# A change to a kernel

A Trainium2 kernel in Tile. Each change is traced through the code before it is run; then its result is given, and at the end why.

## The inputs

From the reference program:

~~~python
kernel_name = 'mk_sandwich_d1_jaxref_r8_cf1b76'
~~~

The reference program's inputs, by name, type and shape:

~~~text
L0_attn_x: float32 [16, 256, 256]
L0_attn_W_Q: float32 [16, 256, 128]
L0_attn_W_K: float32 [16, 256, 128]
L0_attn_W_V: float32 [16, 256, 128]
L0_attn_W_O: float32 [16, 128, 256]
L0_attn_b_Q: float32 [16, 128]
L0_attn_b_K: float32 [16, 128]
L0_attn_b_V: float32 [16, 128]
L0_attn_b_O: float32 [256]
L0_ffn_gate_W_packed: int32 [2048, 128]
L0_ffn_gate_scales: float32 [2048, 8]
L0_ffn_up_W_packed: int32 [2048, 128]
L0_ffn_up_scales: float32 [2048, 8]
L0_ffn_down_W_packed: int32 [256, 1024]
L0_ffn_down_scales: float32 [256, 64]
~~~

## The kernel

This version passes the check below.

~~~python
import math
from collections import deque
from contextlib import ExitStack
import concourse.bass as bass
import concourse.tile as tile
from concourse import mybir
from concourse._compat import with_exitstack
from concourse.masks import make_identity
F32 = mybir.dt.float32
F32R = mybir.dt.float32r
I32 = mybir.dt.int32
BF16 = mybir.dt.bfloat16
AF = mybir.ActivationFunctionType
ALU = mybir.AluOpType
B, S, D, H, E, FF = 16, 256, 256, 16, 128, 2048
P = 128
NT = B * S
TB = 512
NBLK = NT // TB
NG = 8
BIG = 1.0e30
EPS = 1e-5
@with_exitstack
def kernel_body(
    ctx: ExitStack,
    tc: tile.TileContext,
    x: bass.AP,
    wq: bass.AP,
    wk: bass.AP,
    wv: bass.AP,
    wo: bass.AP,
    bq: bass.AP,
    bk: bass.AP,
    bv: bass.AP,
    bo: bass.AP,
    gp: bass.AP,
    gs: bass.AP,
    up: bass.AP,
    us: bass.AP,
    dp: bass.AP,
    ds: bass.AP,
    out: bass.AP,
):
    nc = tc.nc
    qscale = -1.0 / math.sqrt(E)
    const = ctx.enter_context(tc.tile_pool(name="const", bufs=1))
    wp = ctx.enter_context(tc.tile_pool(name="w", bufs=2))
    work = ctx.enter_context(tc.tile_pool(name="work", bufs=2))
    small = ctx.enter_context(tc.tile_pool(name="small", bufs=3))
    dram = ctx.enter_context(tc.tile_pool(name="dram", bufs=1, space=bass.MemoryType.DRAM))
    ps = ctx.enter_context(tc.tile_pool(name="ps", bufs=1, space=bass.MemoryType.PSUM))
    def f(ap):
        return ap.bitcast(F32)
    ident = const.tile([P, P], F32, name="ident")
    make_identity(nc, ident)
    mask = const.tile([P, 2 * P], F32, name="mask")
    nc.gpsimd.memset(mask, 0.0)
    nc.gpsimd.affine_select(
        out=mask[:, P:], in_=mask[:, P:], pattern=[[-1, P]],
        compare_op=ALU.is_ge, fill=BIG, base=0, channel_multiplier=1,
    )
    mhalf = const.tile([P, 4], F32, name="mhalf")
    nc.gpsimd.memset(mhalf, -0.5)
    bqk = const.tile([P, 3, H], F32, name="bqk")
    bqs = const.tile([P, H], F32, name="bqs")
    boT = const.tile([P, 2], F32, name="boT")
    x1d = dram.tile([NT, D], F32, name="x1d")
    XT = {}
    ready = set()
    queue = [None]
    def dma(dst, src):
        if queue[0] is None:
            queue[0] = nc.sync.dma_start(dst, src).ins
            return
        with tc.issue_after(queue[0]):
            queue[0] = nc.sync.dma_start(dst, src).ins
    last = {}
    def run(op, dst, *args, **kw):
        with ExitStack() as behind:
            for m in last.values():
                behind.enter_context(tc.issue_after(m))
            ins = op(dst, *args, **kw)
        last[ins.ins.engine] = ins.ins
        return ins
    V_, G_, A_, N_ = "vgan"
    urgent, behind, splits, idle, made = deque(), deque(), deque(), deque(), deque()
    now = [0]
    late = deque()
    def step(jobs, kinds=None):
        while jobs:
            job, at, kind = jobs[0]
            if kinds and (at > now[0] or kind not in kinds + N_):
                return False
            try:
                to = next(job)
                jobs[0][1:] = (now[0] + to[1], to[0]) if isinstance(to, tuple) else (now[0] + 1, to)
            except StopIteration:
                jobs.popleft()
            if not kinds or kind != N_:
                return True
        return False
    def add(jobs, job, kind):
        jobs.append([job, 0, kind])
    def overdue(time):
        while late and late[0][0] <= time:
            _, do, args = late.popleft()
            do(*args)
    def slot(kinds, *lanes):
        now[0] += 1
        overdue(now[0])
        for jobs in lanes or (splits, urgent, behind, made, idle):
            if step(jobs, kinds):
                return
    def finish(jobs):
        while jobs:
            step(jobs)
            overdue(now[0] + 4)
    def await_(found, key, jobs):
        while key not in found:
            step(jobs)
    def half(t, b, hf):
        r = b * TB + hf * S
        return t[r : r + S, :].rearrange("(t p) d -> p t d", p=P)
    def ln_stats(srcs):
        n = len(srcs)
        st = small.tile([P, 4, 6], F32, tag="st", name="st")
        mv = small.tile([P, 4, 2], F32, tag="mv", name="mv")
        rs = small.tile([P, 4], F32, tag="rs", name="rs")
        for t in range(n):
            run(nc.vector.bn_stats, st[:, t, :], srcs[t])
            if t % 2:
                yield V_
        for t in range(n):
            run(nc.vector.bn_aggr, mv[:, t, :], st[:, t, :])
        run(nc.vector.tensor_scalar, rs[:, :n], mv[:, :n, 1], EPS, None, ALU.add)
        yield G_
        run(nc.gpsimd.tensor_tensor, rs[:, :n], rs[:, :n], mhalf[:, :n], ALU.pow)
        return mv, rs
    def pairs_of_h(ap, out):
        return ap.rearrange("p (two h) -> p two h" if out else "p (h two) -> p two h", two=2)
    def ln_apply(dst, src, mv, rs, t):
        run(nc.gpsimd.tensor_scalar, dst, src, mv[:, t, 0:1], rs[:, t : t + 1], ALU.subtract, ALU.mult)
    def ln_shift(mv, rs, n):
        nb = small.tile([P, 4], F32, tag="nb", name="nb")
        run(nc.vector.scalar_tensor_tensor, nb[:, :n], mv[:, :n, 0], -1.0, rs[:, :n], ALU.mult, ALU.mult)
        return nb
    def ln_apply_act(dst, src, nb, rs, t):
        run(nc.scalar.activation, dst, src, AF.Identity, bias=nb[:, t : t + 1], scale=rs[:, t : t + 1])
    def x_load(src, b, hf, tag=None):
        if tag:
            xs = work.tile([P, 3, D], F32, tag=tag, name="xs")[:, 0:2]
        else:
            xs = work.tile([P, 2, D], F32, tag="xs", name="xs", bufs=4)
        dma(xs, half(src, b, hf))
        return xs
    def wide(name):
        return work.tile([P, 4, D], F32, tag="wide", name=name, bufs=4)
    def spread(hop, tr):
        to = hop.rearrange("(k j) a n -> a j k n", k=4)
        for a in range(4):
            dma(to[a], tr[32 * a : 32 * (a + 1)])
    def turn_tokens(hop, xn):
        tr = wide("xtr").rearrange("p a b -> p (a b)").rearrange("p (k m i) -> p k m i", k=4, m=8)
        for kt in range(2):
            run(
                nc.vector.transpose,
                tr[:, :, 4 * kt : 4 * kt + 4, :].rearrange("p k t i -> p t k i"),
                xn[:, :, kt * P : (kt + 1) * P].rearrange("p t (k j) -> p t k j", k=4),
            )
            yield (V_, 1) if kt == 0 else (N_, 2)
        spread(hop, tr.rearrange("p k m i -> p k (m i)"))
    def split_tokens(key, hop):
        xr = wide("xr")
        dma(xr, hop)
        yield A_, 8
        xr = xr.rearrange("p a (m i) -> p m a i", m=8)
        xt = work.tile([P, 2, 2, TB], F32R, tag="xT", name="xT", bufs=4)
        for kt in range(2):
            src = xr[:, 4 * kt : 4 * kt + 4]
            hi, lo = (xt[:, h, kt, :].rearrange("p (t a i) -> p t a i", t=4, a=4) for h in range(2))
            run(nc.scalar.copy, hi, src)
            run(nc.gpsimd.tensor_tensor, lo, src, f(hi), ALU.subtract)
            if kt == 0:
                yield A_
        XT[key] = xt
        ready.add(key)
    def ln1(b):
        xs = [x_load(x, b, hf) for hf in range(2)]
        yield V_, 7
        mv, rs = yield from ln_stats([xs[hf][:, t, :] for hf in range(2) for t in range(2)])
        xn = wide("xn")
        for t in range(4):
            yield G_
            ln_apply(xn[:, t, :], xs[t // 2][:, t % 2, :], mv, rs, t)
        yield V_
        hop = dram.tile([P, 4, 2 * P], F32, tag="xhop", name="xhop", bufs=2)
        yield from turn_tokens(hop, xn)
        yield N_, 5
        yield from split_tokens((1, b), hop)
    def first_tokens():
        xs = [x_load(x, 0, hf) for hf in range(2)]
        yield V_
        stats = []
        for hf in range(2):
            stats.append((yield from ln_stats([xs[hf][:, t, :] for t in range(2)])))
        w_split(0, "k")
        xn = wide("xn")
        nb = ln_shift(*stats[1], 2)
        for t in range(2):
            mv, rs = stats[0]
            run(
                nc.vector.tensor_scalar,
                xn[:, t, :], xs[0][:, t, :], mv[:, t, 0:1], rs[:, t : t + 1], ALU.subtract, ALU.mult,
            )
        for t in range(2):
            ln_apply_act(xn[:, 2 + t, :], xs[1][:, t, :], nb, stats[1][1], t)
        w_split(0, "q")
        xt = XT[1, 0] = work.tile([P, 2, 2, TB], F32R, tag="xT", name="xT", bufs=4)
        for hf in range(2):
            tp = ps.tile([P, 2, S], F32, tag=("pk", "pq")[hf], name="tpx")
            for kt in range(2):
                for t in range(2):
                    run(
                        nc.tensor.transpose,
                        tp[:, kt, t * P : (t + 1) * P], xn[:, 2 * hf + t, kt * P : (kt + 1) * P], ident,
                    )
            cols = slice(hf * S, (hf + 1) * S)
            hi, lo = xt[:, 0, :, cols], xt[:, 1, :, cols]
            run(nc.scalar.copy, hi, tp)
            run(nc.vector.tensor_tensor, lo, tp, f(hi), ALU.subtract)
        ready.add((1, 0))
    W = {}
    RAW = {}
    WD = {}
    def w_raw(g, n):
        src = {"q": wq, "k": wk, "v": wv, "o": wo}[n]
        raw = work.tile([P, 512], F32, tag="raw", name=f"raw{n}", bufs=6)
        dma(raw, src[g])
        RAW[g, n] = raw
    def w_tile(n):
        return wp.tile([P, 2, 1024 if n == "v" else 512], F32R, tag=f"w{n}", name=f"w{n}", bufs=2)
    def w_view(w):
        return w.rearrange("p s (k c) -> p s k c", k=2)
    HALF = {}
    def w_split(p, n):
        raw = RAW.pop((p, n)).rearrange("p (k c) -> p k c", k=2)
        key, done = p, True
        if n == "v":
            key, done = p // 2, p % 2
            w = HALF.pop(key) if done else w_tile(n)
            if not done:
                HALF[key] = w
            wv_ = w_view(w)[:, :, :, (p % 2) * 256 : (p % 2 + 1) * 256]
        else:
            w = w_tile(n)
            wv_ = w_view(w)
        c = qscale if n == "q" else 1.0
        run(nc.scalar.activation, wv_[:, 0], raw, AF.Copy, scale=c)
        if n in "vo":
            run(nc.gpsimd.tensor_tensor, wv_[:, 1], raw, f(wv_[:, 0]), ALU.subtract)
        else:
            run(nc.vector.scalar_tensor_tensor, wv_[:, 1], raw, c, f(wv_[:, 0]), ALU.mult, ALU.subtract)
        ahead = p + (2 if n == "v" else 1)
        if ahead < NG:
            w_raw(ahead, n)
        if done:
            W[key, n] = w_view(w)
            late.append((now[0] + 4, w_keep, (key, n, w)))
    def w_keep(key, n, w):
        WD[key, n] = dram.tile(list(w.shape), F32, name=f"w{n}{key}")
        dma(WD[key, n], f(w))
    def split(p, n):
        w_split(p, n)
        yield from ()
    def w_get(p, n):
        if p < NG:
            add(splits, split(p, n), A_ if n in "vo" else V_)
        elif p < len(pairs):
            overdue(now[0] + 4)
            if n == "v":
                key, part = p // 2, p % 2
                w = HALF.pop(key) if part else w_tile(n)
                HALF[key] = w
                dma(f(w[:, part]), WD[key % (NG // 2), n][:, part])
                if part:
                    W[key, n] = w_view(HALF.pop(key))
            else:
                w = w_tile(n)
                dma(f(w), WD[p % NG, n])
                W[p, n] = w_view(w)
    MOVING_LAST = ((0, 0), (1, 0), (0, 1))
    STATIONARY_LAST = ((0, 0), (0, 1), (1, 0))
    def mm3(o, terms, passes=STATIONARY_LAST, start=True, stop=True, shared=False):
        todo = [(lhs(a), rhs(c)) for lhs, rhs in terms for a, c in passes]
        for i, (lhs, rhs) in enumerate(todo):
            run(
                nc.tensor.matmul, o, lhs, rhs, start=start and i == 0, stop=stop and i == len(todo) - 1, skip_group_check=shared
            )
    units = [(b, g, j) for b in range(NBLK) for g in range(NG) for j in range(2)]
    N = len(units)
    pairs = [(b, g) for b in range(NBLK) for g in range(NG)]
    Q, K, V, PR, TR, HOP, PT, PH, Z, PO = {}, {}, {}, {}, {}, {}, {}, {}, {}, {}
    after = deque()
    def st_qk(i):
        b, g, j = units[i]
        h = 2 * g + j
        await_(ready, (1, b), urgent)
        await_(W, (i // 2, "k"), splits)
        await_(W, (i // 2, "q"), splits)
        xt = XT[1, b]
        wk_, wq_ = W[i // 2, "k"], W[i // 2, "q"]
        cols = slice(j * E, (j + 1) * E)
        pk = ps.tile([P, TB], F32, tag="pk", name="pk")
        mm3(pk, [(lambda a, kt=kt: wk_[:, a, kt, cols], lambda c, kt=kt: xt[:, c, kt, :]) for kt in range(2)], MOVING_LAST)
        kh = work.tile([P, TB], F32R, tag="kh", name="kh")
        kl = work.tile([P, TB], F32R, tag="kl", name="kl")
        kr = work.tile([P, 2, P], F32, tag="kr", name="kr")
        bias = bqk[:, 1, h : h + 1]
        run(nc.scalar.activation, kh, pk, AF.Identity, bias=bias)
        run(nc.scalar.activation, kr, pk.rearrange("p (a c) -> p a c", a=2)[:, :, 0:P], AF.Identity, bias=bias)
        run(nc.vector.scalar_tensor_tensor, kl, pk, bias, f(kh), ALU.add, ALU.subtract)
        K[i] = (kh, kl, kr)
        pq = ps.tile([P, TB], F32, tag="pq", name="pq")
        mm3(pq, [(lambda a, kt=kt: wq_[:, a, kt, cols], lambda c, kt=kt: xt[:, c, kt, :]) for kt in range(2)], MOVING_LAST)
        qh = work.tile([P, 2, P], F32R, tag="qh", name="qh")
        ql = work.tile([P, 2, P], F32R, tag="ql", name="ql")
        qr = work.tile([P, 2, P], F32, tag="qr", name="qr")
        bias = bqs[:, h : h + 1]
        pq2 = pq.rearrange("p (a c) -> p a c", a=2)
        run(nc.scalar.activation, qh, pq2[:, :, P:], AF.Identity, bias=bias)
        run(nc.scalar.activation, qr, pq2[:, :, 0:P], AF.Identity, bias=bias)
        run(nc.vector.scalar_tensor_tensor, ql, pq2[:, :, P:], bias, f(qh), ALU.add, ALU.subtract)
        Q[i] = (qh, ql, qr)
    def st_v(k):
        w, (hf, bi) = k // 4, divmod(k % 4, 2)
        await_(W, (w, "v"), splits)
        xt, wt = XT[1, w // (NG // 2)], W[w, "v"]
        pv = ps.tile([P, 4 * E], F32, tag="pv", name="pv")
        tok = slice(bi * S + hf * P, bi * S + hf * P + P)
        mm3(pv, [(lambda a, kt=kt: xt[:, a, kt, tok], lambda c, kt=kt: wt[:, c, kt, :]) for kt in range(2)])
        if hf == 0:
            if bi == 0:
                V[w] = [
                    work.tile([P, 2, 4 * E], t, tag=n, name=n) for t, n in ((F32R, "vh"), (F32R, "vl"), (F32, "vr"))
                ]
            vh, vl, _ = V[w]
            run(nc.scalar.copy, vh[:, bi], pv)
            after.append((nc.vector.tensor_tensor, vl[:, bi], pv, f(vh[:, bi]), ALU.subtract))
        else:
            run(nc.scalar.copy, V[w][2][:, bi], pv)
    def st_s(u):
        qh, ql, qr = Q.pop(u)
        kh, kl, kr = K.pop(u)
        pr = work.tile([P, 3, 2, P], F32, tag="pr", name="pr")
        mn = small.tile([P, 2, 2], F32, tag="mn", name="mn")
        sm = small.tile([P, 2, 2], F32, tag="sm", name="sm")
        rc = small.tile([P, 2, 2], F32, tag="rc", name="rc")
        parts = ((0, slice(0, 1)), (1, slice(1, 3)))
        scb = []
        for bi in range(2):
            sc = ps.tile([P, 3 * P], F32, tag="sc", name="sc", bufs=2)
            ks = slice(bi * S, (bi + 1) * S)
            run(nc.tensor.matmul, sc[:, 0:P], qr[:, bi, :], kr[:, bi, :], start=True, stop=True)
            mm3(sc[:, P:], [(lambda a: (qh, ql)[a][:, bi, :], lambda c: (kh, kl)[c][:, ks])])
            for q, cs in ((0, slice(0, P)), (1, slice(P, 3 * P))):
                run(
                    nc.vector.tensor_tensor_reduce,
                    sc[:, cs], sc[:, cs], mask[:, 2 * P - (cs.stop - cs.start) :], scale=1.0, scalar=3.0e38,
                    op0=ALU.add, op1=ALU.min, accum_out=mn[:, bi, q : q + 1],
                )
            scb.append(sc.rearrange("p (a c) -> p a c", a=3))
        while after:
            run(*after.popleft())
        for bi in range(2):
            for q, cs in parts:
                run(
                    nc.scalar.activation, pr[:, cs, bi, :], scb[bi][:, cs, :], AF.Exp,
                    bias=mn[:, bi, q : q + 1], scale=-1.0, accum_out=sm[:, bi, q : q + 1],
                )
            if bi:
                slot(V_, splits, idle, urgent, behind)
            run(nc.vector.reciprocal, rc[:, bi, :], sm[:, bi, :])
            for q, cs in parts:
                run(
                    nc.gpsimd.tensor_scalar, pr[:, cs, bi, :], pr[:, cs, bi, :], rc[:, bi, q : q + 1], 1.0,
                    ALU.mult, ALU.mult,
                )
        PR[u] = pr
    def st_t(u):
        pr = PR.pop(u)
        tr = work.tile([P, 4, 6, 32], F32, tag="tr", name="tr")
        run(
                nc.vector.transpose,
                tr.rearrange("p k m i -> p m k i"), pr.rearrange("p c b (k j) -> p (c b) k j", k=4)
            )
        TR[u] = tr
    def st_w(u):
        HOP[u] = dram.tile([P, 4, 6 * 32], F32, tag="hop", name="hop", bufs=4)
        spread(HOP[u], TR.pop(u).rearrange("p k m i -> p k (m i)"))
    def st_b(u):
        pt = work.tile([P, 4, 6, 32], F32, tag="pt", name="pt")
        dma(pt.rearrange("p a m i -> p a (m i)"), HOP.pop(u))
        PT[u] = pt
    def st_p(u):
        pt = PT.pop(u).rearrange("p a m i -> p m a i")
        ph = work.tile([P, 2, 2, P], F32R, tag="ph", name="ph")
        pl = work.tile([P, 2, 2, P], F32R, tag="pl", name="pl")
        four = [t.rearrange("p c b (a i) -> p (c b) a i", a=4) for t in (ph, pl)]
        run(nc.scalar.copy, four[0], pt[:, 0:4])
        run(nc.gpsimd.tensor_tensor, four[1], pt[:, 0:4], f(four[0]), ALU.subtract)
        PH[u] = (ph, pl, pt)
    def st_z(u):
        b, g, j = units[u]
        ph, pl, pt = PH.pop(u)
        vh, vl, vr = V[u // 4]
        e = slice(u % 4 * E, (u % 4 + 1) * E)
        pz = ps.tile([P, TB], F32, tag="pz", name="pz")
        for bi in range(2):
            o = pz[:, bi * S : (bi + 1) * S]
            mm3(o, [(lambda a: (vh, vl)[a][:, bi, e], lambda c: (ph, pl)[c][:, :, bi, :])], MOVING_LAST, stop=False)
            run(nc.tensor.matmul, o[:, P:], vr[:, bi, e], pt[:, 4 + bi], start=False, stop=True)
        zh = work.tile([P, TB], F32R, tag="zh", name="zh", bufs=3)
        zl = work.tile([P, TB], F32R, tag="zl", name="zl", bufs=3)
        bias = bqk[:, 2, 2 * g + j : 2 * g + j + 1]
        run(nc.scalar.activation, zh, pz, AF.Identity, bias=bias)
        run(nc.vector.scalar_tensor_tensor, zl, pz, bias, f(zh), ALU.add, ALU.subtract)
        Z[u] = (zh, zl)
    def st_o(p, dh):
        b, g = pairs[p]
        await_(W, (p, "o"), splits)
        w = W[p, "o"]
        z = [Z[2 * p + j] for j in range(2)]
        if g == 0:
            PO[b, dh] = ps.tile([P, TB], F32, tag=f"po{dh}", name="po")
        po = PO[b, dh]
        cols = slice(dh * P, (dh + 1) * P)
        mm3(
            po, [(lambda a, j=j: w[:, a, j, cols], lambda c, j=j: z[j][c]) for j in range(2)], MOVING_LAST,
            start=g == 0, stop=g == NG - 1, shared=True,
        )
        if g == NG - 1:
            if dh == 0:
                PO[b] = wide("oT").rearrange("p a b -> p (a b)").rearrange("p (h n) -> p h n", h=2)
            run(nc.scalar.activation, PO[b][:, dh], po, AF.Identity, bias=boT[:, dh : dh + 1])
            if dh == 1:
                add(behind, mid(b, PO.pop(b)), V_)
    def back_tile():
        return wide("oback").rearrange("p a b -> p (a b)").rearrange("p (a h t j) -> p a h t j", a=4, h=2, t=4)
    def back(tr, dh, src):
        return run(
            nc.vector.transpose, tr[:, :, dh].rearrange("p a t j -> p t a j"),
            src.rearrange("p (t a j) -> p t a j", t=4, a=4),
        )
    def back_load(tr):
        hop = dram.tile([P, 4, 2 * P], F32, tag="ohop", name="ohop", bufs=2)
        spread(hop, tr.rearrange("p a h t j -> p a (h t j)"))
        yield N_, 5
        o = wide("o")
        dma(o, hop)
        o = o.rearrange("p k (h t j) -> p t h k j", h=2, t=4)
        return [o[:, t] for t in range(4)]
    def cols4(ap):
        return ap.rearrange("p (h k j) -> p h k j", h=2, k=4)
    HOP2 = {}
    def mid(b, oT):
        tr = back_tile()
        back(tr, 0, oT[:, 0])
        yield V_
        back(tr, 1, oT[:, 1])
        yield N_, 2
        o = yield from back_load(tr)
        xs = [x_load(x, b, hf) for hf in range(2)]
        yield V_, 8
        xt = [xs[t // 2][:, t % 2, :] for t in range(4)]
        mv, rs = yield from ln_stats(o)
        att = wide("att")
        for t in range(4):
            yield G_
            ln_apply(cols4(att[:, t, :]), o[t], mv, rs, t)
        for hf in range(2):
            yield G_
            run(nc.gpsimd.tensor_tensor, xs[hf], xs[hf], att[:, 2 * hf : 2 * hf + 2, :], ALU.add)
        yield V_
        mv, rs = yield from ln_stats(xt)
        for hf in range(2):
            dma(half(x1d, b, hf), xs[hf])
        xn = wide("xn")
        for t in range(4):
            yield G_
            ln_apply(pairs_of_h(xn[:, t, :], True), pairs_of_h(xt[t], False), mv, rs, t)
        yield V_
        HOP2[b] = dram.tile([P, 4, 2 * P], F32, name=f"xhop{b}")
        yield from turn_tokens(HOP2[b], xn)
        ready.add((0, b))
    FW = {}
    FD = {}
    FSRC = {"g": (gp, gs), "u": (up, us), "d": (dp, ds)}
    LD = {}
    def f_load(g, n):
        psrc, ssrc = FSRC[n]
        ld = work.tile([P, 2, 256], F32, tag="raw", name="ld", bufs=6)
        pk, sc = ld[:, 0, :].bitcast(I32), ld[:, 1, :]
        dma(pk, psrc[g])
        dma(sc, ssrc[g].unsqueeze(1).to_broadcast([8, 16, 256]))
        LD[g, n] = pk, sc
    def f_make(g, n, then):
        pk, sc = LD.pop((g, n))
        def small_tile(dtype, name):
            return work.tile([P, 2, 256], dtype, tag="code", name=name, bufs=4)
        c = work.tile([P, 2, 256], I32, tag="raw", name="codes", bufs=6)
        sg, t, v = small_tile(BF16, "sg"), small_tile(BF16, "t"), small_tile(BF16, "v")
        run(nc.vector.tensor_scalar, c[:, 0, :], pk, 15, None, ALU.bitwise_and)
        run(nc.vector.tensor_scalar, c[:, 1, :], pk, 4, 15, ALU.arith_shift_right, ALU.bitwise_and)
        yield V_
        if then:
            f_load(*then)
        run(nc.vector.tensor_scalar, sg, c, 8.0, -2.0, ALU.is_ge, ALU.mult)
        yield V_
        run(nc.vector.tensor_scalar, c, c, 7, None, ALU.bitwise_and)
        yield V_
        run(nc.vector.tensor_scalar, t, c, 2.0, 8.0, ALU.mult, ALU.subtract)
        yield V_
        run(nc.vector.scalar_tensor_tensor, v, c, 0.5, t, ALU.mult, ALU.max)
        yield V_
        run(nc.vector.scalar_tensor_tensor, v, c, 2.0, v, ALU.subtract, ALU.max)
        yield V_
        run(nc.vector.scalar_tensor_tensor, v, sg, 1.0, v, ALU.add, ALU.mult)
        add(made, f_scale(g, n, v, sc), G_)
    def f_scale(g, n, v, sc):
        scb = sc.unsqueeze(1).to_broadcast([P, 2, 256])
        if n == "d":
            full = work.tile([P, 2, 256], F32, tag="raw", name="full", bufs=6)
            w = f_tile(n)
            run(nc.gpsimd.tensor_tensor, full, v, scb, ALU.mult)
            yield A_
            run(nc.scalar.copy, w[:, 0], full)
            run(nc.gpsimd.tensor_tensor, w[:, 1], full, f(w[:, 0]), ALU.subtract)
        else:
            full = work.tile([P, 8, P], F32, tag="eight", name="full", bufs=1)
            run(nc.gpsimd.tensor_tensor, full[:, 0:4].rearrange("p (k c) n -> p k (c n)", k=2), v, scb, ALU.mult)
            w = f_tile("u")
            yield A_
            run(nc.scalar.copy, w[:, 0, 0:4], full[:, 0:4])
            run(nc.gpsimd.tensor_tensor, w[:, 1, 0:4], full[:, 0:4], f(w[:, 0, 0:4]), ALU.subtract)
            yield G_
            a11, a21, a12, a22, s1, s2, s3, s4 = (full[:, m] for m in range(8))
            for o, l, r, op in (
                (s1, a21, a22, ALU.add), (s2, s1, a11, ALU.subtract), (s3, a11, a21, ALU.subtract),
                (s4, a12, s2, ALU.subtract),
            ):
                run(nc.gpsimd.tensor_tensor, o, l, r, op)
            yield A_
            run(nc.scalar.copy, w[:, 0, 4:8], full[:, 4:8])
            run(nc.gpsimd.tensor_tensor, w[:, 1, 4:8], full[:, 4:8], f(w[:, 0, 4:8]), ALU.subtract)
        late.append((now[0] + 4, f_keep, (g, n, w)))
    def f_tile(n):
        if n == "d":
            return wp.tile([P, 2, 2, 256], F32R, tag="fd", name="wd", bufs=2)
        if n == "g":
            return wp.tile([P, 2, 1024], F32R, tag="wv", name="wg", bufs=2).rearrange("p s (m c) -> p s m c", m=8)
        return wp.tile([P, 2, 8, P], F32R, tag="fs", name="wu", bufs=2)
    def f_keep(g, n, w):
        FD[g, n] = dram.tile(list(w.shape), F32, name=f"f{n}{g}")
        dma(FD[g, n], f(w))
    def f_get(k, n):
        sb, g = divmod(k, NG)
        if sb < NSB:
            while (g, n) not in FD:
                step(made if made else idle)
                overdue(now[0] + 4)
            w = f_tile(n)
            dma(f(w), FD[g, n])
            FW[k, n] = w
    NSB = NBLK // 2
    NGRP = NSB * NG
    X = {}
    I = {}
    def x_ops(sb):
        xr = []
        for b in (2 * sb, 2 * sb + 1):
            xr.append(wide("xr"))
            dma(xr[-1], HOP2[b])
        yield A_, 8
        def block(kt, bb):
            return xr[bb].rearrange("p a (m i) -> p m a i", m=8)[:, 4 * kt : 4 * kt + 4]
        def four(ap):
            return ap.rearrange("p (t a i) -> p t a i", t=4, a=4)
        ops = X[sb] = {}
        def put(name, hi, lo, src):
            run(nc.scalar.copy, four(hi), src)
            run(nc.gpsimd.tensor_tensor, four(lo), src, f(four(hi)), ALU.subtract)
            ops[name] = hi, lo
        def pair():
            t = work.tile([P, 2, 2, TB], F32R, tag="xT", name="xT", bufs=4)
            return [(t[:, 0, k], t[:, 1, k]) for k in range(2)]
        def less(o, a, b):
            run(nc.gpsimd.tensor_tensor, o, a, b, ALU.subtract)
        x11, x12, x21, x22 = block(0, 0), block(0, 1), block(1, 0), block(1, 1)
        p1, p2 = pair()
        put("11", *p1, x11)
        yield A_
        put("21", *p2, x21)
        yield G_
        t1, t3, t4 = x11, x12, x21
        less(t1, x12, x11)
        yield G_
        less(t3, x22, x12)
        yield G_
        t2 = four(sb_tile("raw", "xsum", 6))
        less(t2, x22, t1)
        yield A_
        p1, p2 = pair()
        put("t2", *p1, t2)
        yield G_
        less(t4, t2, x21)
        yield A_
        put("t1", *p2, t1)
        yield A_
        w = w_tile("k")
        put("t3", w[:, 0], w[:, 1], t3)
        yield A_
        w = w_tile("q")
        put("22", w[:, 0], w[:, 1], x22)
        yield A_
        hi = work.tile([P, TB], F32R, tag="ph", name="xh")
        lo = work.tile([P, TB], F32R, tag="pl", name="xl")
        put("t4", hi, lo, t4)
    def sb_tile(tag, name, bufs):
        return work.tile([P, TB], F32, tag=tag, name=name, bufs=bufs)
    class Two:
        def __init__(self, k, n):
            self.k, self.n = k, n
            self.w = FW[k, n]
            self.tag = "pk" if n == "g" else "pq"
        def product(self, bank, slot_, op, start):
            sb = self.k // NG
            while sb not in X or op not in X[sb]:
                step(made)
                overdue(now[0] + 4)
            hl = X[sb][op]
            mm3(bank, [(lambda a: self.w[:, a, slot_], lambda c: hl[c])], MOVING_LAST, start=start, shared=True)
        def copy(self, bank, tag, bufs=2):
            t = sb_tile(tag, "part", bufs)
            run(nc.scalar.copy, t, bank)
            return t
        def done(self, c, bb, a, op, b, now_=True):
            t = sb_tile("raw", "sum", 6)
            todo = [(nc.vector.tensor_tensor, t, a, b, op)]
            if now_:
                run(*todo.pop())
            if self.n == "g":
                todo.append((nc.scalar.activation, t, t, AF.Gelu_apprx_tanh))
                GE[self.k, c, bb] = t
            else:
                todo.append((nc.vector.tensor_tensor, t, t, GE.pop((self.k, c, bb)), ALU.mult))
                tag, pool = (("vh", work), ("vl", work), ("vr", work), ("wo", wp))[2 * bb + c]
                i = pool.tile([P, 2, TB], F32R, tag=tag, name="inter", bufs=2)
                todo.append((nc.scalar.copy, i[:, 0], t))
                todo.append((nc.vector.tensor_tensor, i[:, 1], t, f(i[:, 0]), ALU.subtract))
                I[self.k, c, bb] = i, todo[-1]
            pending.extend(todo)
        def m1(self):
            self.a = ps.tile([P, TB], F32, tag=self.tag, name="pa")
            self.product(self.a, 0, "11", True)
            self.m1_ = self.copy(self.a, "kh")
        def m2(self):
            d = ps.tile([P, TB], F32, tag="sc", name="pd2", bufs=2)
            self.product(d, 2, "21", True)
            self.done(0, 0, d, ALU.add, self.m1_)
        def m6(self):
            self.product(self.a, 5, "t2", False)
            self.u2 = self.copy(self.a, "kl")
        def m5(self):
            self.f = ps.tile([P, TB], F32, tag="sc", name="pf", bufs=2)
            self.product(self.f, 4, "t1", True)
            self.m5_ = self.copy(self.f, "zh", 3)
        def m7(self):
            self.product(self.a, 6, "t3", False)
            self.u3 = self.copy(self.a, "zl", 3)
            self.done(1, 1, self.u3, ALU.add, self.m5_, False)
        def m3(self):
            self.product(self.f, 7, "22", False)
            self.done(0, 1, self.f, ALU.add, self.u2)
        def m4(self):
            e = ps.tile([P, TB], F32, tag="sc", name="pe", bufs=2)
            self.product(e, 3, "t4", True)
            self.done(1, 0, self.u3, ALU.subtract, e)
    GE = {}
    GRP = {}
    pending = deque()
    def part(k, name):
        if k < NGRP:
            for n in "gu":
                if (k, n) not in GRP:
                    GRP[k, n] = Two(k, n)
                due = [pending.popleft() for _ in range(min(len(pending), 2 if len(pending) > 4 else 1))]
                getattr(GRP[k, n], name)()
                for op in due:
                    run(*op)
    def quarter(k, c, bb):
        t, last_op = I[k, c, bb]
        while last_op in pending:
            run(*pending.popleft())
        return t
    ACC = {}
    X1 = {}
    def st_d(k, bb, dh):
        if not 0 <= k < NGRP:
            return
        sb, g = divmod(k, NG)
        b = 2 * sb + bb
        w = FW[k, "d"]
        tags = (("po0", "po1"), ("pv", "pz"))[bb]
        if g == 0:
            ACC[b, dh] = ps.tile([P, TB], F32, tag=tags[dh], name="pd")
        po = ACC[b, dh]
        cols = slice(dh * P, (dh + 1) * P)
        i = [quarter(k, c, bb) for c in range(2)]
        mm3(
            po, [(lambda a, c=c: w[:, a, c, cols], lambda s, c=c: i[c][:, s]) for c in range(2)], MOVING_LAST,
            start=g == 0, stop=g == NG - 1, shared=True,
        )
        if g == NG - 1:
            if sb < NSB - 1:
                if dh == 0:
                    ACC[b] = back_tile()
                back(ACC[b], dh, po)
                if dh == 1:
                    add((urgent, behind)[bb], end(b, ACC.pop(b)), N_)
            else:
                if dh == 0:
                    ACC[b] = wide("oT").rearrange("p a b -> p (a b)").rearrange("p (h n) -> p h n", h=2)
                run(nc.scalar.copy, ACC[b][:, dh], po)
                if dh == 1:
                    add(urgent, end_now(b, ACC.pop(b), tags), V_)
    def end(b, tr):
        o = yield from back_load(tr)
        yield V_, 8
        mv, rs = yield from ln_stats(o)
        yield V_
        nb = ln_shift(mv, rs, 4)
        for t in range(4):
            yield A_
            run(nc.scalar.activation, o[t], o[t], AF.Identity, bias=nb[:, t : t + 1], scale=rs[:, t : t + 1])
            to = cols4(X1[b][t // 2][:, t % 2, :])
            run(nc.gpsimd.tensor_tensor, to, to, o[t], ALU.add)
        yield N_, 2
        for hf in range(2):
            dma(half(out, b, hf), X1[b][hf])
    def end_now(b, oT, tags):
        yield V_
        tp = []
        for hf in range(2):
            tp.append(ps.tile([P, 2, D], F32, tag=tags[hf], name="tpo"))
            for t in range(2):
                for dh in range(2):
                    run(
                        nc.tensor.transpose,
                        tp[hf][:, t, dh * P : (dh + 1) * P], oT[:, dh, (2 * hf + t) * P : (2 * hf + t + 1) * P], ident,
                    )
        o = [tp[t // 2][:, t % 2, :] for t in range(4)]
        mv, rs = yield from ln_stats(o)
        nb = ln_shift(mv, rs, 4)
        fa = wide("fa")
        for t in range(2):
            ln_apply_act(fa[:, t, :], o[t], nb, rs, t)
        for t in range(2, 4):
            run(
                nc.vector.tensor_scalar,
                fa[:, t, :], o[t], mv[:, t, 0:1], rs[:, t : t + 1], ALU.subtract, ALU.mult,
            )
        for hf in (1, 0):
            run(nc.vector.tensor_tensor, X1[b][hf], X1[b][hf], fa[:, 2 * hf : 2 * hf + 2, :], ALU.add)
            dma(half(out, b, hf), X1[b][hf])
    first = first_tokens()
    next(first)
    for n in "kqv":
        w_raw(0, n)
    dma(bqk[:, 0, :], bq)
    dma(bqk[:, 1, :], bk)
    dma(bqk[:, 2, :], bv)
    dma(boT, bo)
    w_raw(1, "v")
    w_raw(0, "o")
    warm = ps.tile([P, 4, P], F32, tag="pz", name="warm")
    for n in range(24):
        run(nc.tensor.transpose, warm[:, n % 4, :], ident, ident)
    add(urgent, first, V_)
    finish(urgent)
    run(nc.gpsimd.tensor_scalar, bqs, bqk[:, 0, :], qscale, 1.0, ALU.mult, ALU.mult)
    for p in range(2):
        w_split(p, "v")
    w_get(2, "v")
    def weights(*of):
        for pn, n in of:
            if pn > {"o": -1, "v": 2}.get(n, 0):
                w_get(pn, n)
    for i in range(-4, N + 2):
        p = i // 2
        odd = i % 2 == 1
        if p >= 0 and not odd and p < len(pairs):
            b, g = pairs[p]
            if g == 0 and b + 1 < NBLK:
                add(urgent, ln1(b + 1), N_)
            if b == 0 and g == 7:
                pieces = [(fg, n) for fg in range(NG) for n in "gud"]
                f_load(*pieces[0])
                for m, piece in enumerate(pieces):
                    add(idle, f_make(*piece, pieces[m + 1] if m + 1 < len(pieces) else None), V_)
            if b == NBLK - 1 and g == 2:
                add(made, x_ops(0), N_)
        if not odd:
            weights((p + 3, "k"), (p + 3, "q"))
        if 0 <= i + 3 < N:
            st_s(i + 3)
        slot(V_)
        if i + 4 < N:
            st_qk(i + 4)
        slot(V_, urgent, behind)
        slot(G_)
        slot(G_)
        if 0 <= i + 3 < N:
            st_t(i + 3)
        if 0 <= p - 1 < len(pairs):
            st_o(p - 1, i % 2)
        if 0 <= i < N:
            st_z(i)
        if 0 <= i + 1 < N:
            st_p(i + 1)
        if i + 4 < N:
            st_v(i + 4)
        elif after:
            run(*after.popleft())
        if 0 <= i + 2 < N:
            st_b(i + 2)
        if 0 <= i + 3 < N:
            st_w(i + 3)
        if odd:
            weights((p + 1, "o"), (p + 5, "v"))
        slot(A_ + G_)
        if N - 9 <= i < N - 7:
            f_get(0, "ug"[i - (N - 9)])
        if i >= N - 3:
            for name in (("m1",), ("m2",), ("m6",), (), ())[i - (N - 3)]:
                part(0, name)
    def parts(k, *names):
        for name in names:
            part(k, name)
    for k in range(NGRP + 1):
        sb, g = divmod(k, NG)
        if k < NGRP:
            if g == 2 and sb + 1 < NSB:
                while not {(0, 2 * sb + 2), (0, 2 * sb + 3)} <= ready:
                    step(behind)
                add(made, x_ops(sb + 1), N_)
            if g == NG - 1:
                for b in (2 * sb, 2 * sb + 1):
                    X1[b] = [x_load(x1d, b, hf, ("pr", "tr")[b % 2]) for hf in range(2)]
        if k > 0:
            parts(k, "m1", "m2")
        st_d(k - 1, 1, 0)
        for at, n in (k, "d"), (k + 1, "g"), (k + 1, "u"):
            f_get(at, n)
        slot(V_)
        slot(A_ + G_)
        if k > 0:
            parts(k, "m6")
        parts(k, "m5")
        slot(V_)
        slot(A_ + G_)
        st_d(k - 1, 1, 1)
        slot(V_)
        slot(A_ + G_)
        parts(k, "m7", "m3")
        st_d(k - 1, 0, 0)
        slot(V_)
        slot(A_ + G_)
        parts(k, "m4")
        st_d(k - 1, 0, 1)
        slot(V_)
        slot(A_ + G_)
    finish(urgent)
_OUTS = [((NT, D), "float32")]
def kernel(**inputs):
    import numpy as np
    import concourse.bacc as bacc
    from concourse.bass_utils import run_bass_kernel_spmd
    a = {n.removeprefix("L0_"): np.asarray(v) for n, v in inputs.items()}
    def heads(w):
        return w.reshape(NG, 2, 2, P, E).transpose(0, 3, 2, 1, 4).reshape(NG, P, 512)
    def rows(w):
        return w.reshape(NG, P, 2, P).transpose(0, 3, 2, 1).reshape(NG, P, 256)
    def row_scales(s):
        return s.reshape(NG, P, 2, 8).transpose(0, 3, 2, 1).reshape(NG, 8, 256)
    laid = {
        "x": a["attn_x"].reshape(NT, D),
        "wq": heads(a["attn_W_Q"]),
        "wk": heads(a["attn_W_K"]),
        "wv": heads(a["attn_W_V"]),
        "wo": a["attn_W_O"].reshape(NG, 2, E, D).transpose(0, 2, 1, 3).reshape(NG, P, 512),
        "bq": a["attn_b_Q"].T,
        "bk": a["attn_b_K"].T,
        "bv": a["attn_b_V"].T,
        "bo": a["attn_b_O"].reshape(2, P).T,
        "gp": rows(a["ffn_gate_W_packed"]),
        "gs": row_scales(a["ffn_gate_scales"]),
        "up": rows(a["ffn_up_W_packed"]),
        "us": row_scales(a["ffn_up_scales"]),
        "dp": a["ffn_down_W_packed"].reshape(D, NG, P).transpose(1, 2, 0),
        "ds": a["ffn_down_scales"].reshape(D, NG, 8).transpose(1, 2, 0),
    }
    nc = bacc.Bacc("TRN2", target_bir_lowering=False, num_devices=1, dynamic_dma_scratch_size=1024)
    arrays, args = {}, []
    for name, v in laid.items():
        v = np.ascontiguousarray(v)
        arrays[f"in_{name}"] = v
        args.append(nc.dram_tensor(f"in_{name}", v.shape, mybir.dt.from_np(v.dtype), kind="ExternalInput").ap())
    for i, (shape, dtype) in enumerate(_OUTS):
        dt = mybir.dt.from_np(np.dtype(dtype))
        args.append(nc.dram_tensor(f"out_{i}", shape, dt, kind="ExternalOutput").ap())
    with tile.TileContext(nc) as tc:
        kernel_body(tc, *args)
    r = run_bass_kernel_spmd(nc, [arrays], core_ids=[0])
    return r.results[0]["out_0"].reshape(B, S, D)
~~~

## The check

Each version is built for the chip and then run in the instruction-level simulator with its race detector on. The run must end, and the outputs must be finite and agree with the reference within bounds. A version can fail by a data race, a semaphore race, a deadlock, NaN or inf, wrong values, a read of memory that it has not written, or a refusal by the build. The simulator fills memory that was never written with NaN and refuses most reads of bytes that still belong to an earlier tile. Tile gives a tile its slot at its first write; tiles of one tag take their slots in the order in which the code first writes them, while other ready work may be reordered; a deadlock over slots is found when the kernel is built. The race detector takes semaphore waits and drains, with what follows from them, as order. Queue order serves between TensorE's matmuls and transposes, except in the row-tile case below; on another engine it does not order a compute instruction's write after an earlier compute instruction's read, whatever the distance. It also counts as data races, when nothing orders them, two engines on one PSUM bank and 32-partition quadrant, reads included; two matmuls from different row tiles of one tiling mode into one bank and quadrant; and two Pool instructions in which different Q7 cores both read or both write the same 16 partitions, the cores being counted from each operand's start partition. A wait on an engine's compute instruction covers its earlier compute instructions. Most reads of SBUF or PSUM bytes last written under another tensor's name are refused, padding included.

## Change 1, to the kernel above

~~~diff
--- before.py
+++ after.py
@@ -621,10 +621,15 @@
         yield A_
         w = w_tile("q")
         put("22", w[:, 0], w[:, 1], x22)
-        yield A_
-        hi = work.tile([P, TB], F32R, tag="ph", name="xh")
-        lo = work.tile([P, TB], F32R, tag="pl", name="xl")
-        put("t4", hi, lo, t4)
+        def last_one():
+            hi = work.tile([P, TB], F32R, tag="ph", name="xh")
+            lo = work.tile([P, TB], F32R, tag="pl", name="xl")
+            put("t4", hi, lo, t4)
+        if sb == 0:
+            ops["last"] = last_one
+        else:
+            yield A_
+            last_one()
     def sb_tile(tag, name, bufs):
         return work.tile([P, TB], F32, tag=tag, name=name, bufs=bufs)
     class Two:
@@ -807,7 +812,7 @@
                 f_load(*pieces[0])
                 for m, piece in enumerate(pieces):
                     add(idle, f_make(*piece, pieces[m + 1] if m + 1 < len(pieces) else None), V_)
-            if b == NBLK - 1 and g == 2:
+            if b == NBLK - 1 and g == 0:
                 add(made, x_ops(0), N_)
         if not odd:
             weights((p + 3, "k"), (p + 3, "q"))
@@ -846,6 +851,7 @@
     def parts(k, *names):
         for name in names:
             part(k, name)
+    X[0].pop("last")()
     for k in range(NGRP + 1):
         sb, g = divmod(k, NG)
         if k < NGRP:
~~~

### Trace

1. The diff, hunk by hunk.
- Hunk 1: in `x_ops`, the step for `t4` (tags `ph`, `pl`, reading `x21` in a `wide` tile) becomes `last_one`. For `sb == 0` it is stored in `ops["last"]`, otherwise it runs as before.
- Hunk 2: `add(made, x_ops(0), N_)` moves from g == 2 (i = 116) to g == 0 (i = 112). This touches lane `made` and tags `wide`, `xT`, `raw`, `wk`, `wq`.
- Hunk 3: `X[0].pop("last")()` runs after the attention loop.

2. Hunk 1. Does the late write find its slots and data? The last `st_p` (unit 127) is at i = 126, and `st_z(127)` at i = 127. Both `ph` and `pl` slots are therefore in line to be released before `last_one`. `x21` stays in `xr[0]`, whose last use is `last_one`, so its bytes are kept. `op not in X[sb]` for "t4" is first asked by `m4` at k = 0, after the pop. Engines and shapes are those of the old block. Closed.

3. Hunk 3. Does "last" exist by then? That needs `x_ops(0)` run to its end, so the slots have to be counted. One iteration has six: s1 inside `st_s` (`slot(V_, splits, idle, urgent, behind)`), s2 `slot(V_)`, s3 `slot(V_, urgent, behind)`, s4 and s5 `slot(G_)`, s6 `slot(A_ + G_)`. `now` rises by 6 per iteration.

4. `mid(6)` is added in `st_o(55, 1)` at i = 113 and precedes `made` in the default lane order. Run by hand:
- i = 114: s2 and s3 do the two `back` calls; N steps at 114 s5 and 115 s4; then `yield V_, 8`.
- i = 117: s2, s3 bn_stats. i = 118: s2 bn_aggr, s4 pow, s5 and s6 applies.
- i = 119: s4, s5 applies, s6 add. i = 120: s4 add.
- i = 121: s2, s3 bn_stats. i = 122: s2 aggr, s4 pow, s5 and s6 applies. i = 123: s4, s5 applies.

5. `x_ops(0)` with the change loads at 112 s2 and yields `A_, 8`. Then "11" at 113 s6 and "21" at 114 s6. t1, t3, t2 take 115 s4, s5, s6. "t2" is at 116 s6, t4 at 117 s4, "t1" at 117 s6. 118 s6 and 119 s6 go to `mid(6)`. "t3" is at 120 s6, "22" and the end at 121 s6. So "last" exists at the pop, and step 3 closes without a KeyError.

6. `wk` and `wq` (bufs=2): W63 is requested at i = 120 before "t3" at 120 s6. "t3" then needs W62's slot, freed by `st_qk(125)` at i = 121. Those matmuls need ScalarE work only from before 120 s6 (the reads of `pk` and `pq` by unit 124, the Exp of `st_s(123)`). No cycle here.

7. `xT` has four slots: XT[1,7] plus two for `x_ops`, and XT[1,6] was last read before i = 112. `wide` has four: two `xr` leave two, and `mid(6)` needs at most two at once (oT with oback, o with att, xn with xtr). These close.

8. What else goes through `made`? `f_make` ends with `add(made, f_scale(g, n, v, sc), G_)`, and `made` is a queue: `step` looks only at `jobs[0]`. While `x_ops(0)` is at its head, every `f_scale` waits. Is `idle` empty by i = 112? There are 24 pieces, and `f_make` has six yields, so 7 V steps each, 168 in all.

9. Count of idle steps. They start at i = 14: s1 and s2 at i = 14 and 15 give 4. In each of blocks 1 to 6, s1 always goes to `idle`, 16 steps. s2 goes to `ln1` at offsets 2 and 4, and to `mid` at offsets 3, 6, 7, 10, 11, 13. That leaves 8 for `idle`, so 24 per block and 144 in six. The total at i = 112 is 148 = 21·7 + 1. Pieces 0 to 20 are complete. Piece 20 ends at 111 s1 and its `f_scale` (n = "d", a G then an A step) runs at 111 s4 and s6. Piece 21 has one step done, with 20 steps left.

10. Continue `idle` from i = 112:
- 112: 21:2, 21:3. 113: 21:4, 21:5. 114 s1: 21:6.
- 115 s1: 21:7, so `f_scale(21)` queues behind `x_ops(0)`. 115 s2: 22:1.
- 116: 22:2, 22:3. 117 s1: 22:4. 118 s1: 22:5. 119: 22:6, 22:7, and `f_scale(22)` queues too.
- 120: 23:1, 23:2. 121 s1: 23:3. 122 s1: 23:4. 123 s1: 23:5.

11. When does `f_scale(21)` issue? `x_ops` ends at 121 s6. At i = 122, s4, s5, s6 belong to `mid(6)`; at 123 s4 and s5 as well. The first free G slot is 123 s6. The `f_get` calls at i = 119 and 120 want pieces of group 0, already in `FD`, so they force nothing.

12. Slots of tag `code`, `bufs=4`, for `sg`, `t`, `v`. Step 5 is the first write of `v`: `run(nc.vector.scalar_tensor_tensor, v, c, 0.5, t, ALU.mult, ALU.max)`. At 123 s1 the live tiles are v21 and v22 (each to be read by its `f_scale`), sg23 (read in step 7) and t23 (read by this very instruction). That is four, and v23 is the fifth. It needs v21 released, which is the Pool multiply `full..., v, scb` of `f_scale(21)` at 123 s6.

13. Can that Pool multiply run first? `run` puts every instruction behind the previous one of its own engine with `issue_after`, so the scheduler may not lift it. On VectorE, after the v23 write, comes `run(nc.vector.reciprocal, rc[:, bi, :], sm[:, bi, :])` for bi = 1 of `st_s(126)`; s1 sits just before it. On Pool, that `rc` is read by `pr[:, cs, bi, :]`'s `tensor_scalar`, issued before 123 s6. VectorE waits for Pool's `f_scale(21)`, Pool waits at an earlier instruction for VectorE's reciprocal, and that one stands behind the v23 write. `issue_after` in `run` keeps each engine in code order, so neither side passes. A cycle.

14. Cross-check with the start at i = 116: `f_scale(21)` runs at 115 s4, ahead of `x_ops(0)`. Only v22 is then held, and sg23, t23, v23 fill exactly four slots. The count agrees with the version that passes and shows the move to g == 0 as the cause.

15. Weighing: the `ph`/`pl`, `wk`/`wq`, `wide` and `xT` accesses close. The slot cycle over `code` follows on every schedule, since each engine's order is fixed. Forecast: the build finds a deadlock over slots between the v23 write on VectorE and `f_scale(21)` on Pool. The remaining doubt lies in the hand count of slots, where a shift of one iteration could open the cycle.

Verdict before the run: it deadlocks (chance of passing: 10 in 100).

### Result

The version deadlocked.

~~~text
DeadlockException: Deadlock detected!
Tile v_13789 (needed by I-14111, InstTensorScalarPtr from kernel.py::82) is waiting for a slot of tag 'code' of pool 'work' (bufs=4); all of that tag's slots are held by sg_13787, t_13788, v_12804, v_13243.
If the tiles on a line above must be live at the same time, raise bufs= for their tag or give some of them another tag.
  line 927, in kernel: with tile.TileContext(nc) as tc:
~~~

## Trying a fix

Steps 12 and 13 found it: v_13789 is v23; the holders sg_13787 and t_13788 belong to piece 23, and v_12804 and v_13243 are v21 and v22, queued behind `x_ops(0)`. Five `code` tiles overlap, so the tag needs `bufs=5`; this keeps the early start.

~~~diff
--- before.py
+++ after.py
@@ -507,5 +507,5 @@
         pk, sc = LD.pop((g, n))
         def small_tile(dtype, name):
-            return work.tile([P, 2, 256], dtype, tag="code", name=name, bufs=4)
+            return work.tile([P, 2, 256], dtype, tag="code", name=name, bufs=5)
         c = work.tile([P, 2, 256], I32, tag="raw", name="codes", bufs=6)
         sg, t, v = small_tile(BF16, "sg"), small_tile(BF16, "t"), small_tile(BF16, "v")
~~~

v23 takes the fifth slot, and piece 23 is the last, so nothing later asks for a sixth. The slot adds 1024 bytes per partition; a hand total near 226000 bytes before it should still leave room under 224 KiB less the 1024-byte scratch. By count, `f_scale` of pieces 21 to 23 ends by i = 128, with `fs`, `raw` and `eight` freed in time. A miscount of space or of a delayed release is the remaining risk. Chance of passing: 84 in 100.

The patched version passed the check.

The run confirms that a fifth `code` slot removes the deadlock and that SBUF holds it; the patched version was not run on a chip. It does not confirm the hand total near 226000 bytes, nor that the last `f_scale` ends by i = 128. The patch cures the fault for the check and adds no order. It gives up 1024 bytes per partition, and `f_scale` still waits behind `x_ops(0)`. Another place to mend is that queueing in `made`.

## Why change 1 failed

A tile can take a slot only if the last use that frees one can run without waiting for that tile's own first write. The rule follows from Tile's slots and from `run`, which keeps each engine in code order. Before the change, `f_scale(21)` entered `made` ahead of `x_ops(0)`, so its multiply was issued before the write of v23 and four slots were enough.

On a chip. The build stops while the instructions are being ordered, so no program exists and nothing reaches a chip.

The trace in hindsight. The forecast was right. Step 8 decided it by asking what else passes through `made`, and steps 9 to 13 turned that into a count and a cycle. Recounted, 148 idle steps by i = 112 are 21 pieces of 7 plus one, and the fifth step of piece 23 falls at 123 s1.

Step 14's comparison with the g == 2 start recounts too. The result settles the doubt in step 15 about the slot count. The patched version keeps the g == 0 start and the deferred `last_one` and passes with only the `code` slots raised, which supports what steps 2, 3, 6 and 7 conclude: the pop finds "last", and the other tags close.

To carry over. When a job is moved earlier in a queue that is served only at its head, list the jobs that will wait behind it and the tiles they release. Count the slots of those tags at each first write that comes before those jobs are issued, with each engine held to its issue order.
